# A change to a kernel

A Trainium2 kernel in raw Bass. Each change is traced through the code before it is run; then its result is given, and at the end why.

## The inputs

From the reference program:

~~~python
kernel_name = 'mk_flamingo_gated_d1_seqx_r8_055a3b'
~~~

The reference program's inputs, by name, type and shape:

~~~text
x: float32 [4, 256, 256]
ctx_2048: float32 [4, 256, 256]
g_xattn: float32 [1]
g_ffn: float32 [1]
L0_xattn_ln_w: float32 [256]
L0_xattn_ln_b: float32 [256]
L0_xattn_wq: float32 [2048, 256]
L0_xattn_wq_scale: float32 []
L0_xattn_q_in_scale: float32 [256]
L0_xattn_wqx: float32 [2048, 256]
L0_xattn_wqx_scale: float32 []
L0_xattn_qx_in_scale: float32 [256]
L0_xattn_wk: float32 [1024, 256]
L0_xattn_wk_scale: float32 []
L0_xattn_k_in_scale: float32 [256]
L0_xattn_wv: float32 [1024, 256]
L0_xattn_wv_scale: float32 []
L0_xattn_v_in_scale: float32 [256]
L0_xattn_w_kv_x: float32 [2048, 256]
L0_xattn_qln_w: float32 [128]
L0_xattn_qln_b: float32 [128]
L0_xattn_kln_w: float32 [128]
L0_xattn_kln_b: float32 [128]
L0_xattn_qxln_w: float32 [128]
L0_xattn_qxln_b: float32 [128]
L0_xattn_kxln_w: float32 [128]
L0_xattn_kxln_b: float32 [128]
L0_xattn_wproj: float32 [256, 4096]
L0_xattn_proj_w_scale: float32 []
L0_xattn_proj_in_scale: float32 []
L0_xattn_proj_smooth: float32 [4096]
L0_ffn_w_gate: float32 [256, 8]
L0_ffn_w1: float32 [8, 256, 512]
L0_ffn_w3: float32 [8, 256, 512]
L0_ffn_w2: float32 [8, 512, 256]
~~~

## The kernel

This version passes the check below. Parts that the changes do not touch are left out, as marked.

~~~python
from collections import namedtuple
from contextlib import ExitStack
import concourse.bass as bass
from concourse import mybir
P = 128
F32, F32R = mybir.dt.float32, mybir.dt.float32r
BF16, F16, I16 = mybir.dt.bfloat16, mybir.dt.float16, mybir.dt.int16
ALU = mybir.AluOpType
ACT = mybir.ActivationFunctionType
AX = mybir.AxisListType.X
EPS = 1e-5
FP8_MAX = 448.0
GRID = 2.0 ** -8
CLIP = FP8_MAX * GRID
ROUND7 = 1.5 * 2.0 ** 23 * 2.0 ** 7
ROWS = 1.5 * 2.0 ** 23 * P
C_LNW, C_LNB, C_INS, C_HLN, C_SMOOTH, C_SCAL = 0, 2, 4, 12, 20, 52
N_COLS = 60
S_WQ, S_WQX, S_WK, S_WV, S_PROJ, S_PIN, S_GX, S_GF = range(8)
# ... lines 20 to 28 stand in the diff
    KT = H // P
    ST = S // P
    D = P
    G = 8
    BLK = 8 * D
    NC_C = 6
    HC = 2 * S
    es = ExitStack()
    with es:
        def sb(name, shape, dt=F32):
            return es.enter_context(nc.sbuf_tensor(name, shape, dt))
        def sem(name):
            return es.enter_context(nc.semaphore(name))
        def bank(name):
            return es.enter_context(nc.psum_tensor(name, [P, 512], F32))
# ... lines 44 to 58 left out
        x1 = spare[:].rearrange("p (t h) -> p t h", t=NT)
# ... lines 60 to 66 left out
        wp_raw = sb("wp_raw", [P, 4, H])
        wp_ring = sb("wp_ring", [P, 2, 2, 4, H], F32R)
# ... lines 69 to 72 left out
        shared = sb("shared", [P, 2 * 2 * S + 3 * HC])
        qk = shared[:, 2 * 2 * S:]
# ... lines 75 to 82 left out
        probs = shared[:, 0:2 * 2 * S].rearrange("p (s t) -> p s t", s=2)
        pt_hi = sb("pt_hi", [P, ST * 2, S], F32R)
        pt_lo = sb("pt_lo", [P, ST * 2, S], F32R)
        y_bf = sb("y_bf", [P, 2, 2 * S], BF16)
        y16 = sb("y16", [P, 2, 2 * S], F16)
        cq = sb("cq", [P, 2, 2, 2 * S], F32R)
# ... lines 89 to 93 left out
        cols_loaded = sem("cols_loaded")
        x_loaded = [sem(f"x_loaded_{c}") for c in range(3)]
        ctx_loaded = [sem(f"ctx_loaded_{c}") for c in range(3)]
        w_loaded, wp_loaded = sem("w_loaded"), sem("wp_loaded")
        consts_ready, ln_stats, ln_chain, ln_rstd = sem("consts_ready"), sem("ln_stats"), sem("ln_chain"), sem("ln_rstd")
        z_ready, zt_done = sem("z_ready"), sem("zt_done")
        xq_y, xq_clip, xq_grid, xq_ready = sem("xq_y"), sem("xq_clip"), sem("xq_grid"), sem("xq_ready")
        first_centred = sem("first_centred")
        ln_shift_part, ln_shift = sem("ln_shift_part"), sem("ln_shift")
        ctx_hi_done, ctx_split = sem("ctx_hi_done"), sem("ctx_split")
        w_summed, w_centred = sem("w_summed"), sem("w_centred")
        w_hi_done, w_ready = sem("w_hi_done"), sem("w_ready")
        wp_hi_done, wp_ready = sem("wp_hi_done"), sem("wp_ready")
        pj_done, stats_ready, var_eps, rstd_ready, normq_done, normkv_done = (
            sem("pj_done"), sem("stats_ready"), sem("var_eps"), sem("rstd_ready"),
            sem("normq_done"), sem("normkv_done"))
        tq_done, aff_done, qhi_done, khi_done, ksplit_done, qsplit_done, xsplit_done = (
            sem("tq_done"), sem("aff_done"), sem("qhi_done"), sem("khi_done"), sem("ksplit_done"),
            sem("qsplit_done"), sem("xsplit_done"))
        scores_done, max_done, exp_done, rsum_ready, probs_ready = (
            sem("scores_done"), sem("max_done"), sem("exp_done"), sem("rsum_ready"), sem("probs_ready"))
        pt_done, pthi_done, ptlo_done = sem("pt_done"), sem("pthi_done"), sem("ptlo_done")
        pv_done, o_read, clip_done, grid_done, cq_done = (
            sem("pv_done"), sem("o_read"), sem("clip_done"), sem("grid_done"), sem("cq_done"))
        out_done, acc_read = sem("out_done"), sem("acc_read")
        gated, x_reloaded, x1_ready = sem("gated"), sem("x_reloaded"), sem("x1_ready")
        x1_stats, x1_mean, x1_eps, x1_rstd_ready = sem("x1_stats"), sem("x1_mean"), sem("x1_eps"), sem("x1_rstd_ready")
        xnt_turned, xnt_ready, logits_done, capped = sem("xnt_turned"), sem("xnt_ready"), sem("logits_done"), sem("capped")
        choice_chain, chosen_ready = sem("choice_chain"), sem("chosen_ready")
        act_gate, w_meaned, w_scales_ready = sem("act_gate"), sem("w_meaned"), sem("w_scales_ready")
        ones_set, inverted = sem("ones_set"), sem("inverted")
        pool_gate, sync_gate, var_eps0 = sem("pool_gate"), sem("sync_gate"), sem("var_eps0")
# ... lines 126 to 128 left out
        E = route.gate_w.shape[2]
        T_LANE, T_BEFORE = firsts[0], firsts[-1]
        xnT = [start[:, b * KT * S:(b + 1) * KT * S].rearrange("p (k t) -> p k t", k=KT) for b in range(B)]
# ... lines 132 to 157 left out
        block = es.enter_context(nc.Block())
# ... lines 159 to 162 left out
        def _(sp):
# ... lines 164 to 166 left out
            def load_w(g):
                for blk, src, at, n in ((0, wq_v, g * 2 * D, 2), (2, wq_v, g * 2 * D + 2 * G * D, 2),
                                        (4, wq_v, g * D + 4 * G * D, 1), (7, wq_v, g * D + 5 * G * D, 1),
                                        (5, wkv_v, g * D, 1), (6, wkv_v, g * D + G * D, 1)):
                    sp.dma_start(w_raw[:, :, blk * D:(blk + n) * D],
                                 src[:, :, bass.ds(at, n * D)]).then_inc(w_loaded, 16)
            def load_wp(g):
                for a in range(2):
                    sp.dma_start(wp_raw[:, 2 * a:2 * a + 2, :],
                                 wp_v[:, bass.ds(g * 2 + a * 2 * G, 2), :]).then_inc(wp_loaded, 16)
            def load_x(c):
                t = slice(*chunks[c])
                sp.dma_start(acc[:, t], x.rearrange("b (s p) h -> p (b s) h", p=P)[:, t]).then_inc(x_loaded[c], 16)
            def load_ctx(c):
                t = slice(chunks[c][0] * P, chunks[c][1] * P)
                sp.dma_start(ctx_raw[:, :, t], ctxT.rearrange("(k p) t -> p k t", p=P)[:, :, t]).then_inc(ctx_loaded[c], 16)
            load_x(0)
            sp.dma_start(col[:], cols).then_inc(cols_loaded, 16)
            sp.dma_start(ident[:], eye).then_inc(cols_loaded, 16)
# ... lines 186 to 191 left out
            load_wp(0)
            with sp.Fori(1, G) as g:
                sp.wait_ge(w_ready, g)
                sp.sem_inc(sync_gate, 1)
                load_w(g)
                sp.wait_ge(wp_ready, g)
                sp.sem_inc(sync_gate, 1)
                load_wp(g)
            sp.dma_start(route.gate_w[:], w_gate.rearrange("(k p) e -> p k e", p=P)).then_inc(route.gw_loaded, 16)
            sp.dma_start(route.table[:], tables).then_inc(route.gw_loaded, 16)
# ... lines 202 to 212 stand in the diff
                n = 2 * v + st if free is None else free
                t0 = (b * ST + st) * P
                if above(n, 0):
                    pe.wait_ge(normq_done, n)
                for typ, c0 in ((0, 0), (1, 2 * D)):
                    for i, (k, part) in enumerate(((0, 0), (0, 1), (1, 0), (1, 1))):
                        m = pe.matmul(to[:, c0:c0 + 2 * D], xq[:, typ, k, t0:t0 + P],
                                      w_ring[:, par, part, k, c0:c0 + 2 * D], start=i == 0, stop=i == 3)
                m.then_inc(pj_done, 1)
            def project_kv(v, par, b, st, to=pj_b, free=None):
# ... lines 223 to 226 left out
                for typ, c0, o0 in ((2, 4 * D, 0), (3, 7 * D, 3 * D)):
                    for i, (k, part) in enumerate(((0, 0), (0, 1), (1, 0), (1, 1))):
                        pe.matmul(to[:, o0:o0 + D], xq[:, typ, k, t0:t0 + P],
                                  w_ring[:, par, part, k, c0:c0 + D], start=i == 0, stop=i == 3)
                trio = [(k, c, part) for k in range(KT) for c, part in ((ctx_hi, 0), (ctx_hi, 1), (ctx_lo, 0))]
                for i, (k, c, part) in enumerate(trio):
                    m = pe.matmul(to[:, D:3 * D], c[:, k, t0:t0 + P], w_ring[:, par, part, k, 5 * D:7 * D],
                                  start=i == 0, stop=i == len(trio) - 1)
                m.then_inc(pj_done, 1)
            def scores(u, b, a, st):
# ... lines 237 to 244 left out
                kc = 2 * HC + a * S
                for h in range(2):
                    qc = a * HC + h * S + st * P
                    for i, (l, r) in enumerate(((qk_hi, qk_hi), (qk_hi, qk_lo), (qk_lo, qk_hi))):
                        m = pe.matmul(s_bank[st][:, h * S:(h + 1) * S], l[:, b % 2, qc:qc + P],
                                      r[:, b % 2, kc:kc + S], start=i == 0, stop=i == 2)
                m.then_inc(scores_done, 1)
            def turn_probs(u, a, st):
# ... lines 253 to 256 left out
                for kt in range(ST):
                    for h in range(2):
                        c = (kt * 2 + h) * P
                        m = pe.transpose(pt_bank[:, c:c + P], probs[:, st, h * S + kt * P:h * S + (kt + 1) * P], ident[:])
                m.then_inc(pt_done, 1)
            def turn_heads(u, b, i, to=hd_bank):
# ... lines 263 to 266 left out
                for j, blk in enumerate(((0, 1), (4, 5), (2, 3))[i]):
                    for st in range(ST):
                        c = (j * ST + st) * P
                        m = pe.transpose(to[:, c:c + P], qn[:, b % 2, st, blk * D:(blk + 1) * D], ident[:])
                m.then_inc(tq_done, 1)
            def values(u, b, a):
# ... lines 273 to 277 left out
                for i, (kt, l, r) in enumerate(trio):
# ... lines 279 to 282 left out
            def out_project(g, par, b, u, st):
# ... lines 284 to 290 left out
                for a in range(2):
                    for h in range(2):
                        for part in range(2):
                            m = pe.matmul(acc_bank[:, st * H:(st + 1) * H],
                                          cq[:, b % 2, a, h * S + st * P:h * S + (st + 1) * P],
                                          wp_ring[:, par, part, 2 * a + h, :], start=n == 0, stop=n == 7)
# ... lines 297 to 299 left out
            def turn_input(c):
# ... lines 301 to 303 left out
                for k in range(KT):
                    for j, t in enumerate(range(*chunks[c])):
                        to = t_bank[c][:, (k * 2 + j) * P:(k * 2 + j + 1) * P] if c < 2 else t_bank[k][:, j * P:(j + 1) * P]
                        m = pe.transpose(to, acc[:, t, k * P:(k + 1) * P], ident[:])
# ... lines 308 to 420 left out
            pe.wait_ge(route.gw_loaded, 32)
# ... lines 422 to 425 left out
            pe.wait_ge(route.tables_cast, 3)
# ... lines 427 to 434 left out
            pe.matmul(route.bank[:, 2 * NT * E:(2 * NT + 1) * E], route.ones[:], route.bias[:],
                      start=False, stop=True).then_inc(route.ranked, 1)
        @block.scalar
        def _(act):
# ... lines 439 to 495 left out
            act.activation(route.fgate[:], col[:, C_SCAL + S_GF:C_SCAL + S_GF + 1], ACT.Tanh).then_inc(route.f_gated, 1)
# ... lines 497 to 594 left out
            act.wait_ge(route.gw_loaded, 32)
            act.copy(route.before[:], route.table[:, T_BEFORE:T_BEFORE + P]).then_inc(route.tables_cast, 1)
# ... lines 597 to 613 left out
        def _(dve):
            def head_bc(r, n):
                return r.rearrange("p (n o) -> p n o", o=1).broadcast_to([P, n, D])
            def normalise_q(v, b, st, src=pj_a):
                dve.wait_ge(rstd_ready, 2 * v + st + 1)
                dve.tensor_tensor(qn[:, b % 2, st, 0:4 * D].rearrange("p (n d) -> p n d", d=D),
                                  src[:].rearrange("p (n d) -> p n d", d=D), head_bc(rstd[:, st, 0:4], 4),
                                  ALU.mult).then_inc(normq_done, 1)
            def normalise_kv(v, b, st, src=pj_b):
# ... lines 623 to 626 left out
                dve.tensor_tensor(v_lo[:, b, st, :], src[:, 2 * D:4 * D], v_hi[:, b, st, :].bitcast(F32),
                                  ALU.subtract).then_inc(normkv_done, 1)
            def split_heads(u, b, i):
# ... lines 630 to 636 left out
                dve.tensor_tensor(qk_lo[:, b % 2, c], qk[:, c], qk_hi[:, b % 2, c].bitcast(F32),
                                  ALU.subtract).then_inc((qsplit_done, ksplit_done, xsplit_done)[i], 1)
# ... lines 639 to 642 left out
            def row_sum(u, a, st):
                dve.wait_ge(exp_done, 4 * u + 2 * a + st + 1)
                dve.reciprocal(rsum[:, st, :], psumm[:, st, :]).then_inc(rsum_ready, 1)
            def probs_lo(u, a, st):
                dve.wait_ge(pthi_done, 4 * u + 2 * a + st + 1)
                c = slice(st * P, (st + 1) * P)
                dve.tensor_tensor(pt_lo[:, :, c], pt_bank[:].rearrange("p (n s) -> p n s", n=4),
                                  pt_hi[:, :, c].bitcast(F32), ALU.subtract).then_inc(ptlo_done, 1)
            def quantise(u, a):
# ... lines 652 to 657 left out
                dve.tensor_scalar(y16[:, a, :].bitcast(I16), y16[:, a, :].bitcast(I16), ROUND7, -ROUND7,
                                  ALU.add, ALU.add).then_inc(grid_done, 1)
            def accumulate(u, b):
# ... lines 661 to 664 left out
                else:
                    dve.tensor_tensor(a, acc_bank[:], a, ALU.add).then_inc(acc_read, 1)
            def x1_tiles(b):
# ... lines 668 to 671 left out
                for t in tiles:
                    dve.scalar_tensor_tensor(x1[:, t, :], acc[:, t, :], attn_gate[:, 0:1], x1[:, t, :],
                                             ALU.mult, ALU.add).then_inc(x1_ready, 1)
                for t in tiles:
                    dve.wait_ge(x1_ready, t + 1)
                    dve.bn_stats(x1_stat6[:, t, :], x1[:, t, :]).then_inc(x1_stats, 1)
# ... lines 678 to 680 left out
            def x1_normalise(b):
                dve.wait_ge(x1_rstd_ready, b + 1)
                for t in range(b * ST, (b + 1) * ST):
                    dve.tensor_scalar(acc[:, t, :], x1[:, t, :], x1_mv[:, t, 0:1], x1_rstd[:, t:t + 1],
                                      ALU.subtract, ALU.mult).then_inc(row_norm, 1)
            def sum_weights(g, k):
                dve.wait_ge(w_loaded, 16 * W_DMAS * (g + 1))
                dve.tensor_reduce(w_sum[:, k], w_raw[:, k, 0:NC_C * D].rearrange("p (n d) -> p n d", d=D), AX,
                                  ALU.add).then_inc(w_summed, 1)
                dve.wait_ge(w_summed, KT * g + (1 - k if g == 0 else k) + 1)
                dve.tensor_scalar(w_mean[:, k], w_sum[:, k], -1.0 / D, None, ALU.mult).then_inc(w_meaned, 1)
# ... lines 692 to 708 left out
            def row_stats(c):
                tiles = range(*chunks[c])
                dve.wait_ge(x_loaded[c], 16)
                for t in tiles:
                    dve.bn_stats(stat6[:, t, :], acc[:, t, :]).then_inc(ln_chain, 1)
# ... lines 714 to 726 left out
            def round_in(m):
                to = input_part(m)[2].bitcast(I16)
                dve.wait_ge(xq_clip, m + 1)
                dve.tensor_scalar(to, to, ROUND7, -ROUND7, ALU.add, ALU.add).then_inc(xq_grid, 1)
# ... lines 731 to 736 left out
            def ctx_rest(c):
                dve.wait_ge(ctx_hi_done, c + 1)
                t = slice(chunks[c][0] * P, chunks[c][1] * P)
                dve.tensor_tensor(ctx_lo[:, :, t], ctx_raw[:, :, t], ctx_hi[:, :, t].bitcast(F32),
                                  ALU.subtract).then_inc(ctx_split, 1)
            dve.memset(route.ones[:], 1.0).then_inc(route.tables_cast, 1)
            dve.memset(route.bias[:], (P - 1) / 2.0 / P).then_inc(route.tables_cast, 1)
# ... lines 744 to 816 left out
            dve.tensor_tensor(gate[:, 1:2], col[:, C_SCAL + S_PROJ:C_SCAL + S_PROJ + 1],
                              col[:, C_SCAL + S_PIN:C_SCAL + S_PIN + 1], ALU.mult).then_inc(gated, 1)
            dve.wait_ge(gated, 2)
            dve.tensor_tensor(attn_gate[:], gate[:, 0:1], gate[:, 1:2], ALU.mult).then_inc(gated, 1)
# ... lines 821 to 886 left out
            def link(m):
                chain[0] += 1
                m.then_inc(choice_chain, 1)
                dve.wait_ge(choice_chain, chain[0])
            def over_e(v, n):
                return v.rearrange("p (t o) -> p t o", o=1).broadcast_to([P, n, E])
            def choose(tiles, part):
                n, c = len(tiles), slice(tiles[0], tiles[-1] + 1)
                lanes = route.table[:, T_LANE:T_LANE + E].rearrange("p (o e) -> p o e", o=1).broadcast_to([P, n, E])
                dve.wait_ge(capped, part)
                for t in tiles:
                    m = dve.max(route.top[:, t, :], route.cap[:, t, :])
                link(m)
                for t in tiles:
                    m = dve.max_index(route.top_i[:, t, :], route.top[:, t, :], route.cap[:, t, :])
                link(m)
                link(dve.tensor_copy(route.top_f[:, c], route.top_i[:, c, 0:TOP]))
                for j in range(TOP):
                    m = dve.tensor_tensor(route.pick[:, j, c], lanes, over_e(route.top_f[:, c, j], n), ALU.is_equal)
                link(m)
                dve.tensor_tensor(route.chosen[:, c], route.pick[:, 0, c], route.pick[:, 1, c], ALU.add).then_inc(chosen_ready, 1)
# ... lines 908 to 918 left out
            dve.wait_ge(route.gw_loaded, 32)
            choose(range(NT - ST), 1)
            choose(range(NT - ST, NT), 2)
            dve.tensor_tensor(route.gap[:, :, 0:E], route.cap[:], over_e(route.top[:, :, 0], NT), ALU.subtract)
            dve.tensor_tensor(route.gap[:, :, E:E + TOP], route.top[:, :, 0:TOP],
                              route.top[:, :, 0:1].broadcast_to([P, NT, TOP]), ALU.subtract).then_inc(route.gap_ready, 1)
        @block.gpsimd
        def _(pool):
# ... lines 927 to 930 left out
            def power(v, st):
                n = 2 * v + st
                wait(stats_ready, n + 1)
                pool.tensor_scalar(rstd[:, st, 0:6], ssq[:, st, 0:6], EPS, 1.0, ALU.add, ALU.mult).then_inc(var_eps, 1)
                wait(var_eps, n + 1)
                pool.tensor_tensor(rstd[:, st, 0:6], rstd[:, st, 0:6], half[:, 0:6], ALU.pow).then_inc(rstd_ready, 1)
            def scale_probs(u, a, st):
                wait(rsum_ready, 4 * u + 2 * a + st + 1)
                for h in range(2):
                    c = slice(h * S, (h + 1) * S)
                    m = pool.tensor_scalar(probs[:, st, c], probs[:, st, c], rsum[:, st, h:h + 1], 1.0,
                                           ALU.mult, ALU.mult)
                m.then_inc(probs_ready, 1)
            def heads_hi(u, b, i):
                wait(aff_done, 3 * u + i + 1)
                c = slice(i // 2 * HC, (i // 2 + 1) * HC)
                pool.tensor_scalar(qk_hi[:, b % 2, c], qk[:, c], 1.0, 1.0, ALU.mult, ALU.mult).then_inc(qhi_done, 1)
            def widen(u, b, a):
# ... lines 949 to 951 left out
                pool.tensor_scalar(cq[:, b % 2, a, :], y16[:, a, :], 1.0 / GRID, 1.0, ALU.mult, ALU.mult)\
                    .then_inc(cq_done, 1)
            def x1_power(b):
                pool.wait_ge(x1_mean, (b + 1) * ST)
                r = x1_rstd[:, b * ST:(b + 1) * ST]
                pool.tensor_scalar(r, x1_mv[:, b * ST:(b + 1) * ST, 1], EPS, 1.0, ALU.add, ALU.mult).then_inc(x1_eps, 1)
                pool.wait_ge(x1_eps, b + 1)
                pool.tensor_tensor(r, r, half[:, 0:ST], ALU.pow).then_inc(x1_rstd_ready, 1)
            def wp_hi(g, par, a):
# ... lines 961 to 965 left out
                pool.tensor_scalar(wp_ring[:, par, 0, n], wp_raw[:, n], 1.0, 1.0, ALU.mult, ALU.mult).then_inc(wp_hi_done, 1)
            def wp_lo(g, par, a):
                wait(wp_hi_done, 2 * g + a + 1)
                n = slice(2 * a, 2 * a + 2)
                m = pool.tensor_tensor(wp_ring[:, par, 1, n], wp_raw[:, n], wp_ring[:, par, 0, n].bitcast(F32),
                                       ALU.subtract)
                if a == 1:
                    m.then_inc(wp_ready, 1)
            def row_power(c):
                t = slice(*chunks[c])
                pool.wait_ge(ln_stats, c + 1)
                pool.tensor_scalar(lnr[:, t], mv[:, t, 1], 1.0 + EPS, EPS * EPS, ALU.mult, ALU.add).then_inc(var_eps0, 1)
                pool.wait_ge(var_eps0, c + 1)
                pool.tensor_tensor(lnr[:, t], lnr[:, t], half[:, t], ALU.pow).then_inc(ln_rstd, 1)
            def row_shift():
                t = slice(*chunks[2])
                pool.wait_ge(ln_rstd, 3)
                pool.tensor_tensor(ln_mr[:, t], mv[:, t, 0], lnr[:, t], ALU.mult).then_inc(ln_shift_part, 1)
                pool.wait_ge(ln_shift_part, 1)
                pool.tensor_scalar(ln_mr[:, t], ln_mr[:, t], -1.0, 1.0, ALU.mult, ALU.mult).then_inc(ln_shift, 1)
            def centre_first():
                pool.wait_ge(w_meaned, 1)
                pool.wait_ge(w_scales_ready, 1)
                for n in range(NC_C):
                    w = w_raw[:, 1, n * D:(n + 1) * D]
                    pool.tensor_scalar(w, w, w_mean[:, 1, n:n + 1], w_scale[:, 1, n:n + 1], ALU.add, ALU.mult)
                w = w_raw[:, 1, 7 * D:8 * D]
                pool.tensor_scalar(w, w, w_scale[:, 1, 7:8], 1.0, ALU.mult, ALU.mult).then_inc(first_centred, 1)
            def widen_in(m):
                _, _, y, to = input_part(m)
                pool.wait_ge(xq_grid, m + 1)
                pool.tensor_scalar(to, y.rearrange("p (k t) -> p k t", k=to.shape[1]), 1.0 / GRID, 1.0,
                                   ALU.mult, ALU.mult).then_inc(xq_ready, 1)
# ... lines 999 to 1054 left out
                    widen(u - 1, b1, 1)
                scale_probs(u, 1, 0)
                if below(u + 2):
                    power(u + 2, 1)
                if prep:
                    if b >= 2:
                        wp_lo(g + 1, 1 - par, b - 2)
            steps(step)
            scale_probs(U - 1, 1, 1)
            widen(U - 1, B - 1, 0)
            x1_power(B - 3)
# ... lines 1066 to 1072 stand in the diff
    es = ExitStack()
    with es:
        def sb(name, shape, dt=F32):
            return es.enter_context(nc.sbuf_tensor(name, shape, dt))
        def sem(name):
            return es.enter_context(nc.semaphore(name))
        def bank(name):
            return es.enter_context(nc.psum_tensor(name, [P, 512], F32))
        table, top, pick, gap = route.table, route.top, route.pick, route.gap
        w1_sb = sb("w1_sb", [P, E, KT, I])
        w3_sb = sb("w3_sb", [P, E, KT, I])
        w2_sb = sb("w2_sb", [P, E, IT, H])
        total = sb("total", [P, NT])
        rows_of = sb("rows_of", [P, E])
        pairs = sb("pairs", [P, E, E])
        end_row = sb("end_row", [P, E])
        first_row = sb("first_row", [P, E])
        passed = sb("passed", [P, SLOTS, E])
        slot_f = sb("slot_f", [P, SLOTS])
        slot_expert = sb("slot_expert", [P, SLOTS], mybir.dt.int32)
        row = sb("row", [P, NT, E])
        row_pick = sb("row_pick", [P, TOP, NT, E])
        row_f = sb("row_f", [P, TOP, NT])
        prob = sb("prob", [P, NT, E + TOP])
        row_slot = sb("row_slot", [P, TOP * NT])
        row_place = sb("row_place", [P, TOP * NT])
        at_place = sb("at_place", [P, TOP * NT, P], BF16)
        at_slot = sb("at_slot", [P, TOP * NT, SLOTS], BF16)
        id_slot = sb("id_slot", [P, 2, TOP * NT, SLOTS], BF16)
        slot_token = sb("slot_token", [P, SLOTS], mybir.dt.uint32)
        factor = sb("factor", [P, TOP, NT])
        left = sb("left", [P, 2, TOP * NT])
        factor_part = sb("factor_part", [P, 3, TOP * NT], BF16)
# ... lines 1106 to 1111 stand in the diff
        hid = sb("hid", [P, 2, I])
        hidT = sb("hidT", [P, 2, I])
        y_sb = sb("y_sb", [P, 2, H])
        h1_bank = [bank("h1_0"), bank("h1_1")]
        h3_bank = [bank("h3_0"), bank("h3_1")]
        ht_bank, xt_bank = bank("ht_bank"), bank("xt_bank")
        y_bank = [route.bank, bank("y_1")]
        e_loaded, routed, exped, ranked = sem("e_loaded"), sem("routed"), sem("exped"), route.ranked
        sloted, pool_placed = sem("sloted"), sem("pool_placed")
        slots_known = sem("slots_known")
        slot_loaded = [sem("slot_loaded_0"), sem("slot_loaded_1")]
        placed, tokens_found, tokens_known = sem("placed"), sem("tokens_found"), sem("tokens_known")
# ... lines 1124 to 1130 stand in the diff
        block = es.enter_context(nc.Block())
        QUARTER = TOP * NT // 4
        def steps(eng, step):
            for n in range(3):
                step(n, n % 2)
            with eng.Fori(0, (SLOTS - 7) // 2) as pair:
                step(2 * pair + 3, 1)
                step(2 * pair + 4, 0)
            for n in range(SLOTS - 4, SLOTS):
                step(n, n % 2)
        def least(value, n):
            return not isinstance(value, int) or value >= n
        def loads(n, par):
            return 8 * (n - par) + 16
        @block.sync
        def _(sp):
            with sp.Fori(0, E) as e:
                sp.dma_start(w1_sb[:, bass.ds(e, 1)].rearrange("p e k i -> p (e k) i"),
                             w1[bass.ds(e, 1)].rearrange("e (k p) i -> p (e k) i", p=P)).then_inc(e_loaded, 16)
                sp.dma_start(w3_sb[:, bass.ds(e, 1)].rearrange("p e k i -> p (e k) i"),
                             w3[bass.ds(e, 1)].rearrange("e (k p) i -> p (e k) i", p=P)).then_inc(e_loaded, 16)
                sp.dma_start(w2_sb[:, bass.ds(e, 1)].rearrange("p e k i -> p (e k) i"),
                             w2[bass.ds(e, 1)].rearrange("e (k p) i -> p (e k) i", p=P)).then_inc(e_loaded, 16)
# ... lines 1154 to 1162 stand in the diff
                pe.wait_ge(slot_loaded[par], loads(n, par))
                if least(n, 1):
                    pe.wait_ge(xt_ready, n)
                for k in range(KT):
                    m = pe.transpose(xt_bank[:, k * P:(k + 1) * P], xs[:, par, k * P:(k + 1) * P], ident[:])
                m.then_inc(xt_done, 1)
            def hidden(n, par):
                e = pe.value_load(slot_expert[0:1, bass.ds(n, 1)], min_val=0, max_val=E - 1)
                pe.wait_ge(e_loaded, 48 * (e + 1))
                pe.wait_ge(xt_ready, n + 1)
                if least(n, 2):
                    pe.wait_ge(hid_ready, n - 1)
                for bk, w in ((h1_bank, w1_sb), (h3_bank, w3_sb)):
                    for k in range(KT):
                        m = pe.matmul(bk[par][:], xsT[:, par, k, :],
                                      w[:, bass.ds(e, 1), k, :].rearrange("p e i -> p (e i)"), start=k == 0, stop=k == KT - 1)
                    m.then_inc(h_done, 1)
            def turn_hidden(n, par):
# ... lines 1181 to 1183 left out
                for j in range(IT):
                    m = pe.transpose(ht_bank[:, j * P:(j + 1) * P], hid[:, par, j * P:(j + 1) * P], ident[:])
                m.then_inc(ht_done, 1)
            def down(n, par):
                e = pe.value_load(slot_expert[0:1, bass.ds(n, 1)], min_val=0, max_val=E - 1)
# ... lines 1189 to 1191 left out
                for j in range(IT):
                    m = pe.matmul(y_bank[par][:, 0:H], hidT[:, par, j * P:(j + 1) * P],
                                  w2_sb[:, bass.ds(e, 1), j, :].rearrange("p e i -> p (e i)"), start=j == 0, stop=j == IT - 1)
                m.then_inc(y_done, 1)
            pe.wait_ge(pool_placed, 1)
            for n in range(TOP * NT):
                if n % QUARTER == 0:
                    pe.wait_ge(placed, n // QUARTER + 1)
                for part in range(2):
                    m = pe.matmul(y_bank[1][:, 0:SLOTS], at_place[:, n, :], id_slot[:, part, n, :],
                                  start=n == 0 and part == 0, stop=n == TOP * NT - 1 and part == 1)
            m.then_inc(tokens_found, 1)
            pe.wait_ge(weighed, 1)
            for n in range(TOP * NT):
                for part in range(3):
# ... lines 1207 to 1215 stand in the diff
                    pe.wait_ge(scales_known, 1)
                    pe.wait_ge(tokens_known, 1)
                if not isinstance(n, int) or n + 2 < SLOTS:
                    turn_rows(n + 2, par)
                if not isinstance(n, int) or n + 1 < SLOTS:
                    hidden(n + 1, 1 - par)
                turn_hidden(n, par)
                if least(n, 1):
                    down(n - 1, 1 - par)
            steps(pe, step)
            down(SLOTS - 1, 0)
        @block.scalar
        def _(act):
            act.wait_ge(route.gap_ready, 1)
# ... lines 1230 to 1237 left out
            def step(n, par):
# ... lines 1239 to 1242 left out
                if not isinstance(n, int) or n + 2 < SLOTS:
# ... lines 1244 to 1250 left out
        def _(dve):
            chain = [0]
            def link(m):
                chain[0] += 1
                m.then_inc(routed, 1)
                dve.wait_ge(routed, chain[0])
            def over_e(v, n=NT):
                return v.rearrange("p (t o) -> p t o", o=1).broadcast_to([P, n, E])
            def over_rows(v, n=NT):
                return v.rearrange("p (o e) -> p o e", o=1).broadcast_to([P, n, E])
            def over_slots(v):
                return v.rearrange("p (n o) -> p n o", o=1).broadcast_to([P, TOP * NT, SLOTS])
            dve.wait_ge(ranked, 1)
            link(dve.tensor_scalar(rows_of[:], y_bank[0][:, 2 * NT * E:(2 * NT + 1) * E], ROWS, ROWS, ALU.add, ALU.subtract))
            link(dve.tensor_tensor(pairs[:], table[:, T_BEFORE8:T_BEFORE8 + E * E].rearrange("p (e f) -> p e f", f=E),
                                   over_rows(rows_of[:], E), ALU.mult))
            link(dve.tensor_reduce(first_row[:], pairs[:], AX, ALU.add))
            link(dve.scalar_tensor_tensor(row[:], y_bank[0][:, NT * E:2 * NT * E].rearrange("p (t e) -> p t e", e=E),
                                          -(P - 1) / 2.0, over_rows(first_row[:]), ALU.add, ALU.add))
            link(dve.tensor_tensor(row_pick[:].rearrange("p j t e -> p j (t e)"), pick[:].rearrange("p j t e -> p j (t e)"),
                                   row[:].rearrange("p (o t) e -> p o (t e)", o=1).broadcast_to([P, TOP, NT * E]), ALU.mult))
            link(dve.tensor_reduce(row_f[:].rearrange("p j t -> p (j t)"), row_pick[:].rearrange("p j t e -> p (j t) e"), AX, ALU.add))
            rows = row_f[:].rearrange("p j t -> p (j t)")
            link(dve.tensor_scalar(row_slot[:], rows, ROWS, ROWS, ALU.add, ALU.subtract))
            dve.tensor_tensor(at_slot[:], table[:, T_SLOT:T_SLOT + SLOTS].rearrange("p (o s) -> p o s", o=1)
                              .broadcast_to([P, TOP * NT, SLOTS]), over_slots(row_slot[:]), ALU.is_equal).then_inc(sloted, 1)
            link(dve.tensor_tensor(row_place[:], rows, row_slot[:], ALU.subtract))
            dve.tensor_scalar(off_place[:], row_place[:], -1.0, table[:, T_ROW:T_ROW + 1], ALU.mult, ALU.add).then_inc(sloted, 1)
            for n in range(0, TOP * NT, QUARTER):
                dve.tensor_tensor(at_place[:, n:n + QUARTER, :],
                                  table[:, T_PLACE:T_PLACE + P].rearrange("p (o r) -> p o r", o=1).broadcast_to([P, QUARTER, P]),
                                  row_place[:, n:n + QUARTER].rearrange("p (n o) -> p n o", o=1).broadcast_to([P, QUARTER, P]),
                                  ALU.is_equal).then_inc(placed, 1)
            link(dve.tensor_tensor(end_row[:], first_row[:], rows_of[:], ALU.add))
            link(dve.tensor_tensor(passed[:], over_rows(end_row[:], SLOTS),
                                   table[:, T_SLOT:T_SLOT + SLOTS].rearrange("p (s o) -> p s o", o=1).broadcast_to([P, SLOTS, E]),
                                   ALU.is_le))
            dve.wait_ge(tokens_found, 1)
            dve.tensor_scalar(slot_token[:], y_bank[1][:, 0:SLOTS], table[:, T_ROW:T_ROW + 1], NT * P + (P - 1) / 2.0,
                              ALU.add, ALU.add).then_inc(tokens_known, 1)
            dve.wait_ge(exped, 1)
            dve.wait_ge(route.f_gated, 1)
            link(dve.tensor_reduce(total[:], prob[:, :, 0:E], AX, ALU.add))
            link(dve.reciprocal(total[:], total[:]))
            link(dve.tensor_scalar(total[:], total[:], route.fgate[:, 0:1], None, ALU.mult))
            link(dve.tensor_tensor(factor[:], prob[:, :, E:E + TOP].rearrange("p t j -> p j t"),
                                   total[:].rearrange("p (o t) -> p o t", o=1).broadcast_to([P, TOP, NT]), ALU.mult))
            whole = factor[:].rearrange("p j t -> p (j t)")
            link(dve.tensor_copy(factor_part[:, 0, :], whole))
            link(dve.tensor_tensor(left[:, 0, :], whole, factor_part[:, 0, :], ALU.subtract))
            link(dve.tensor_copy(factor_part[:, 1, :], left[:, 0, :]))
            link(dve.tensor_tensor(left[:, 1, :], left[:, 0, :], factor_part[:, 1, :], ALU.subtract))
            link(dve.tensor_copy(factor_part[:, 2, :], left[:, 1, :]))
            for part in range(3):
                m = dve.tensor_tensor(scale_slot[:, part], at_slot[:], over_slots(factor_part[:, part, :]), ALU.mult)
            m.then_inc(weighed, 1)
            link(dve.tensor_reduce(slot_f[:], passed[:], AX, ALU.add))
            dve.tensor_scalar(slot_expert[:], slot_f[:], float(E - 1), None, ALU.min).then_inc(slots_known, 1)
# ... lines 1309 to 1314 stand in the diff
                    dve.wait_ge(scattered, 16 * (n - 1))
                dve.tensor_scalar(y_sb[:, par, :], y_bank[par][:, 0:H], row_scale[:, bass.ds(n, 1)], None,
                                  ALU.mult).then_inc(y_copied, 1)
            def step(n, par):
                dve.wait_ge(silu_done, n + 1)
                dve.wait_ge(h_done, 2 * n + 2)
                if least(n, 2):
                    dve.wait_ge(ht_done, n - 1)
# ... lines 1323 to 1328 stand in the diff
        def _(pool):
            pool.wait_ge(sloted, 1)
            pool.tensor_tensor(id_slot[:, 0], at_slot[:], table[:, T_TILE:T_TILE + TOP * NT].rearrange("p (n o) -> p n o", o=1)
                               .broadcast_to([P, TOP * NT, SLOTS]), ALU.mult)
            pool.wait_ge(sloted, 2)
            pool.tensor_tensor(id_slot[:, 1], at_slot[:], off_place[:].rearrange("p (n o) -> p n o", o=1)
                               .broadcast_to([P, TOP * NT, SLOTS]), ALU.mult).then_inc(pool_placed, 1)
            pool.wait_ge(route.hat_stored, 32)
            pool.wait_ge(tokens_known, 1)
            def load(n, par):
                if n >= 2:
# ... lines 1340 to 1354 stand in the diff
                if n >= 1:
                    scatter(n - 1, (n - 1) % 2)
            scatter(SLOTS - 1, (SLOTS - 1) % 2)
def slot_count(tokens, experts):
    return (2 * tokens + experts * (P - 1)) // P
def block_kernel(nc, x, ctxT, wT, wkvT, wpT, cols, eye, w_gate, w1, w3, w2, tables, out):
# ... lines 1361 to 1367 stand in the diff
    with es:
        def sb(name, shape, dt=F32):
            return es.enter_context(nc.sbuf_tensor(name, shape, dt))
        acc = sb("acc", [P, T, H])
        attn_gate = sb("attn_gate", [P, 1])
        ident = sb("ident", [P, P])
        col = sb("col", [P, N_COLS])
        half = sb("half", [P, 8])
# ... lines 1376 to 1391 stand in the diff
        firsts.append(at)
        at += width
    return firsts
def tables(np, tokens, experts):
    middle = np.arange(P) - (P - 1) / 2.0
    earlier = np.tril(np.ones((experts, experts), np.float32), -1)
    flat = [np.arange(experts), earlier.ravel(), np.arange(slot_count(tokens, experts)) * P,
            np.tile(np.arange(0, tokens, P), 2) - tokens, middle]
    same = np.tile(np.concatenate(flat).astype(np.float32), (P, 1))
    return np.concatenate([same, middle.astype(np.float32)[:, None], np.triu(np.ones((P, P), np.float32), 1)], axis=1)
def kernel(**inputs):
# ... lines 1403 to 1409 left out
    def spread(v):
        return np.broadcast_to(v.reshape(1, 1), (P, 1))
    cols = np.concatenate(
# ... lines 1413 to 1415 left out
        + [spread(a[n]) for n in ("wq_scale", "wqx_scale", "wk_scale", "wv_scale", "proj_w_scale", "proj_in_scale",
                                  "g_xattn", "g_ffn")], axis=1)
    arrays = {
        "x": i["x"],
        "ctxT": i["ctx_2048"].reshape(-1, i["x"].shape[-1]).T,
        "wT": np.concatenate([a[n].T for n in ("wq", "wqx", "wk", "wv")], axis=1),
# ... lines 1422 to 1426 left out
        "w1": i["L0_ffn_w1"],
        "w3": i["L0_ffn_w3"],
        "w2": i["L0_ffn_w2"],
        "tables": tables(np, i["x"].shape[0] * i["x"].shape[1], i["L0_ffn_w1"].shape[0]),
# ... lines 1431 to 1433 left out
    args = [nc.dram_tensor(k, v.shape, mybir.dt.from_np(v.dtype), kind="ExternalInput").ap() for k, v in arrays.items()]
    out = nc.dram_tensor("out", i["x"].shape, F32, kind="ExternalOutput").ap()
# ... lines 1436 to 1438 left out
~~~

## The check

Each version is built for the chip and then run in the instruction-level simulator with its race detector on. The run must end, and the outputs must be finite and agree with the reference within bounds. A version can fail by a data race, a semaphore race, a deadlock, NaN or inf, wrong values, a read of memory that it has not written, or a refusal by the build. The simulator fills memory that was never written with NaN and refuses most reads of bytes that still belong to an earlier tile. The race detector takes semaphore waits and drains, with what follows from them, as order. Queue order serves between TensorE's matmuls and transposes, except in the row-tile case below; on another engine it does not order a compute instruction's write after an earlier compute instruction's read, whatever the distance. It also counts as data races, when nothing orders them, two engines on one PSUM bank and 32-partition quadrant, reads included; two matmuls from different row tiles of one tiling mode into one bank and quadrant; and two Pool instructions in which different Q7 cores both read or both write the same 16 partitions, the cores being counted from each operand's start partition. A wait on an engine's compute instruction covers its earlier compute instructions. Most reads of SBUF or PSUM bytes last written under another tensor's name are refused, padding included.

## Change 1, to the kernel above

~~~diff
--- before.py
+++ after.py
@@ -20,9 +20,9 @@
 CAP = 30.0
 TOP = 2
 Route = namedtuple("Route", "gate_w table ones before bias cap top top_i top_f pick chosen gap fgate bank "
-                            "gw_loaded hat_stored sums_begun tables_cast f_gated gap_ready ranked")
+                            "no_row row_cleared gw_loaded hat_stored sums_begun tables_cast f_gated gap_ready ranked")
 def attention(nc, x, ctxT, wT, wkvT, wpT, cols, eye, w_gate, tables, firsts, acc, attn_gate, ident, col, half, spare, row_norm,
-              route, x_hat, row_sum):
+              route, x_hat, out):
     B, S, H = x.shape
     T = B * S
     NT = T // P
@@ -202,11 +202,11 @@
             sp.wait_ge(w_ready, G)
             sp.dma_start(x1, x.rearrange("b (s p) h -> p (b s) h", p=P)).then_inc(x_reloaded, 16)
             sp.wait_ge(row_norm, NT)
-            hat_rows, sum_rows = (d.rearrange("(t p) h -> p t h", p=P) for d in (x_hat, row_sum))
+            hat_rows = x_hat.rearrange("(t p) h -> p t h", p=P)
             sp.dma_start(hat_rows[:, 0:NT], acc[:]).then_inc(route.hat_stored, 16)
-            sp.dma_start(hat_rows[:, NT:NT + 1], acc[:, 0:1]).then_inc(route.hat_stored, 16)
-            sp.dma_start(sum_rows[:, 0:NT], x1).then_inc(route.sums_begun, 16)
-            sp.dma_start(sum_rows[:, NT:NT + 1], x1[:, 0:1]).then_inc(route.sums_begun, 16)
+            sp.wait_ge(route.row_cleared, 1)
+            sp.dma_start(hat_rows[:, NT:NT + 1], route.no_row[:]).then_inc(route.hat_stored, 16)
+            sp.dma_start(out.rearrange("b (s p) h -> p (b s) h", p=P), x1).then_inc(route.sums_begun, 16)
         @block.tensor
         def _(pe):
             def project_q(v, par, b, st, to=pj_a, free=None):
@@ -1066,7 +1066,8 @@
             x1_power(B - 2)
             widen(U - 1, B - 1, 1)
             x1_power(B - 1)
-def experts(nc, w1, w3, w2, firsts, out, acc, ident, route, x_hat, row_sum, SLOTS):
+            pool.memset(route.no_row[:], 0.0).then_inc(route.row_cleared, 1)
+def experts(nc, w1, w3, w2, firsts, out, acc, ident, route, x_hat, SLOTS):
     NT, H = acc.shape[1:]
     E, _, I = w1.shape
     KT, IT = H // P, I // P
@@ -1106,6 +1107,19 @@
         off_place = sb("off_place", [P, TOP * NT])
         scale_slot = sb("scale_slot", [P, 3, TOP * NT, SLOTS], BF16)
         row_scale = sb("row_scale", [P, SLOTS])
+        chosen = route.chosen
+        last_start = sb("last_start", [P, E])
+        late = sb("late", [P, E])
+        in_last = sb("in_last", [P, E], BF16)
+        over = sb("over", [P, E])
+        fill_place = sb("fill_place", [P, E])
+        fill_off = sb("fill_off", [P, E])
+        fill_at_slot = sb("fill_at_slot", [P, E, SLOTS], BF16)
+        fill_id = sb("fill_id", [P, 2, E, SLOTS], BF16)
+        fill_at_place = sb("fill_at_place", [P, E, P], BF16)
+        row_out = sb("row_out", [P, SLOTS])
+        wrap = sb("wrap", [P, SLOTS])
+        slot_out = sb("slot_out", [P, SLOTS], mybir.dt.uint32)
         xs = sb("xs", [P, 2, H])
         xsT = sb("xsT", [P, 2, KT, P])
         act_h = sb("act_h", [P, 2, I])
@@ -1124,7 +1138,9 @@
         xt_done, xt_ready = sem("xt_done"), sem("xt_ready")
         h_done, silu_done, hid_ready, ht_done, ht_ready, y_done, y_copied = (
             sem("h_done"), sem("silu_done"), sem("hid_ready"), sem("ht_done"), sem("ht_ready"), sem("y_done"), sem("y_copied"))
-        stored, scattered = sem("stored"), sem("scattered")
+        scattered = sem("scattered")
+        last_known, last_ranked, fill_known, fill_found, out_known = (
+            sem("last_known"), sem("last_ranked"), sem("fill_known"), sem("fill_found"), sem("out_known"))
         weighed, scales_found, scales_known = sem("weighed"), sem("scales_found"), sem("scales_known")
         expert_gate = sem("expert_gate")
         T_LANE, T_BEFORE8, T_SLOT, T_TILE, T_PLACE, T_ROW, T_BEFORE = firsts
@@ -1154,9 +1170,6 @@
                 sp.wait_ge(e_loaded, 48 * (e + 1))
                 sp.sem_inc(expert_gate, 1)
             sp.wait_ge(scattered, 16 * SLOTS)
-            sp.dma_start(out.rearrange("b s h -> (b s) h").rearrange("(p r) h -> p (r h)", p=P),
-                         row_sum[0:NT * P].rearrange("(p r) h -> p (r h)", p=P)).then_inc(stored, 16)
-            sp.wait_ge(stored, 16)
         @block.tensor
         def _(pe):
             def turn_rows(n, par):
@@ -1207,9 +1220,21 @@
                     m = pe.matmul(y_bank[0][:, 0:SLOTS], at_place[:, n, :], scale_slot[:, part, n, :],
                                   start=n == 0 and part == 0, stop=n == TOP * NT - 1 and part == 2)
             m.then_inc(scales_found, 1)
+            def rank_last():
+                pe.wait_ge(last_known, 1)
+                pe.matmul(y_bank[1][:, SLOTS:SLOTS + E], route.before[:], in_last[:], start=True, stop=True).then_inc(last_ranked, 1)
+            def find_fill():
+                pe.wait_ge(fill_known, 1)
+                for t in range(E):
+                    for part in range(2):
+                        m = pe.matmul(y_bank[1][:, SLOTS:2 * SLOTS], fill_at_place[:, t, :], fill_id[:, part, t, :],
+                                      start=t == 0 and part == 0, stop=t == E - 1 and part == 1)
+                m.then_inc(fill_found, 1)
             pe.wait_ge(slots_known, 1)
+            rank_last()
             turn_rows(0, 0)
             hidden(0, 0)
+            find_fill()
             turn_rows(1, 1)
             def step(n, par):
                 if isinstance(n, int) and n == 0:
@@ -1309,6 +1334,36 @@
             dve.wait_ge(scales_found, 1)
             dve.tensor_copy(row_scale[:], y_bank[0][:, 0:SLOTS]).then_inc(scales_known, 1)
             dve.wait_ge(scales_known, 1)
+            def last_rows():
+                tokens = [v[:].rearrange("p t e -> p (t e)")[:, 0:E * E:E + 1] for v in (chosen, row)]
+                link(dve.tensor_scalar(last_start[:], end_row[:], -float(P), None, ALU.add))
+                link(dve.scalar_tensor_tensor(late[:], last_start[:], -(P - 1) / 2.0, tokens[1], ALU.add, ALU.is_le))
+                dve.tensor_tensor(in_last[:], late[:], tokens[0], ALU.mult).then_inc(last_known, 1)
+                dve.tensor_tensor(over[:], y_bank[0][:, 2 * NT * E:2 * NT * E + E], rows_of[:], ALU.subtract)
+                dve.tensor_tensor(fill_at_slot[:], table[:, T_SLOT:T_SLOT + SLOTS].rearrange("p (o s) -> p o s", o=1).broadcast_to([P, E, SLOTS]),
+                                  last_start[:].rearrange("p (e o) -> p e o", o=1).broadcast_to([P, E, SLOTS]), ALU.is_equal)
+            def fill_places():
+                dve.wait_ge(last_known, 1)
+                dve.wait_ge(last_ranked, 1)
+                link(dve.scalar_tensor_tensor(fill_place[:], y_bank[1][:, SLOTS:SLOTS + E], -1.0, over[:], ALU.mult, ALU.add))
+                link(dve.scalar_tensor_tensor(fill_place[:], in_last[:], float(NT * P), fill_place[:], ALU.mult, ALU.add))
+                link(dve.tensor_scalar(fill_place[:], fill_place[:], table[:, T_ROW:T_ROW + 1], (P + 1) / 2.0, ALU.add, ALU.add))
+                link(dve.tensor_scalar(fill_off[:], fill_place[:], -1.0, table[:, T_ROW:T_ROW + 1], ALU.mult, ALU.add))
+                for part, v in enumerate((table[:, T_TILE:T_TILE + E], fill_off[:])):
+                    dve.tensor_tensor(fill_id[:, part], fill_at_slot[:], v.rearrange("p (e o) -> p e o", o=1).broadcast_to([P, E, SLOTS]),
+                                      ALU.mult)
+            def fill_table():
+                for e in range(0, E, QUARTER):
+                    m = dve.tensor_tensor(fill_at_place[:, e:e + QUARTER, :],
+                                          table[:, T_PLACE:T_PLACE + P].rearrange("p (o r) -> p o r", o=1).broadcast_to([P, QUARTER, P]),
+                                          fill_place[:, e:e + QUARTER].rearrange("p (e o) -> p e o", o=1).broadcast_to([P, QUARTER, P]),
+                                          ALU.is_equal)
+                m.then_inc(fill_known, 1)
+            def out_rows_known():
+                dve.wait_ge(fill_found, 1)
+                link(dve.tensor_tensor(row_out[:], y_bank[1][:, SLOTS:2 * SLOTS], slot_token[:], ALU.add))
+                link(dve.tensor_scalar(wrap[:], row_out[:], float(NT * P), -float(NT * P), ALU.is_ge, ALU.mult))
+                dve.tensor_tensor(slot_out[:], row_out[:], wrap[:], ALU.add).then_inc(out_known, 1)
             def take_y(n, par):
                 dve.wait_ge(y_done, n + 1)
                 if least(n, 2):
@@ -1323,6 +1378,10 @@
                 dve.tensor_tensor(hid[:, par, :], h3_bank[par][:], act_h[:, par, :], ALU.mult).then_inc(hid_ready, 1)
                 if least(n, 1):
                     take_y(n - 1, 1 - par)
+            last_rows()
+            fill_places()
+            fill_table()
+            out_rows_known()
             steps(dve, step)
             take_y(SLOTS - 1, 0)
         @block.gpsimd
@@ -1340,15 +1399,17 @@
                     pool.wait_ge(xt_done, n - 1)
                 pool.indirect_dma_start(xs[:, par, :], None, x_hat,
                                         bass.IndirectOffsetOnAxis(ap=slot_token[:, n:n + 1], axis=0)).then_inc(slot_loaded[par], 16)
+            out_rows = out.rearrange("b s h -> (b s) h")
             def scatter(n, par):
                 pool.wait_ge(y_copied, n + 1)
                 if n >= 1:
                     pool.wait_ge(scattered, 16 * n)
-                pool.indirect_dma_start(row_sum, bass.IndirectOffsetOnAxis(ap=slot_token[:, n:n + 1], axis=0),
+                pool.indirect_dma_start(out_rows, bass.IndirectOffsetOnAxis(ap=slot_out[:, n:n + 1], axis=0),
                                         y_sb[:, par, :], None, compute_op=ALU.add).then_inc(scattered, 16)
             for n in range(4):
                 load(n, n % 2)
-            pool.wait_ge(route.sums_begun, 32)
+            pool.wait_ge(route.sums_begun, 16)
+            pool.wait_ge(out_known, 1)
             for n in range(SLOTS):
                 if n + 4 < SLOTS:
                     load(n + 4, n % 2)
@@ -1361,7 +1422,6 @@
     B, S, H = x.shape
     slots = slot_count(B * S, w1.shape[0])
     x_hat = nc.dram_tensor("x_hat", [B * S + P, H], F32).ap()
-    row_sum = nc.dram_tensor("row_sum", [B * S + P, H], F32).ap()
     T, E = B * S // P, w1.shape[0]
     firsts = table_columns(E, slots, TOP * T)
     es = ExitStack()
@@ -1376,16 +1436,16 @@
         spare = sb("spare", [P, T * H])
         row_norm = es.enter_context(nc.semaphore("row_norm"))
         route = Route(
-            gate_w=sb("gate_w", [P, H // P, E]), table=sb("table", [P, tables.shape[1]]), ones=sb("ones", [P, P], BF16),
+            no_row=sb("no_row", [P, 1, H]), gate_w=sb("gate_w", [P, H // P, E]), table=sb("table", [P, tables.shape[1]]), ones=sb("ones", [P, P], BF16),
             before=sb("before", [P, P], BF16), bias=sb("bias", [P, E], BF16), cap=sb("cap", [P, T, E]), top=sb("top", [P, T, 8]),
             top_i=sb("top_i", [P, T, 8], mybir.dt.uint32), top_f=sb("top_f", [P, T, TOP]), pick=sb("pick", [P, TOP, T, E]),
             chosen=sb("chosen", [P, T, E], BF16), gap=sb("gap", [P, T, E + TOP]), fgate=sb("fgate", [P, 1]),
             bank=es.enter_context(nc.psum_tensor("route_bank", [P, 512], F32)),
-            **{n: es.enter_context(nc.semaphore(n)) for n in ("gw_loaded", "hat_stored", "sums_begun", "tables_cast", "f_gated",
+            **{n: es.enter_context(nc.semaphore(n)) for n in ("row_cleared", "gw_loaded", "hat_stored", "sums_begun", "tables_cast", "f_gated",
                                                               "gap_ready", "ranked")})
         attention(nc, x, ctxT, wT, wkvT, wpT, cols, eye, w_gate, tables, firsts, acc, attn_gate, ident, col, half, spare, row_norm,
-                  route, x_hat, row_sum)
-        experts(nc, w1, w3, w2, firsts, out, acc, ident, route, x_hat, row_sum, slots)
+                  route, x_hat, out)
+        experts(nc, w1, w3, w2, firsts, out, acc, ident, route, x_hat, slots)
 def table_columns(experts, slots, rows):
     at, firsts = 0, []
     for width in (experts, experts * experts, slots, rows, P, 1, P):
~~~

### Trace

1. Hunks in the diff's order.
   - `Route` gains `no_row` and `row_cleared`; `attention` takes `out` in place of `row_sum`.
   - SP stores x1 straight into `out` (`sums_begun` now one DMA, 16) and stores `no_row` into the last 128 rows of `x_hat`.
   - Pool memsets `no_row`; `experts` loses `row_sum`.
   - New SBUF: `last_start`, `late`, `in_last`, `over`, `fill_*`, `row_out`, `wrap`, `slot_out`.
   - Semaphore `stored` goes; `last_known`, `last_ranked`, `fill_known`, `fill_found`, `out_known` come.
   - SP's final copy goes.
   - PE gains `rank_last` (`y_bank[1]` columns SLOTS:SLOTS+E) and `find_fill` (columns SLOTS:2*SLOTS).
   - DVE gains `last_rows`, `fill_places`, `fill_table`, `out_rows_known`.
   - Pool scatters into `out` by `slot_out`, after `sums_begun` 16 and `out_known` 1.
   - `row_sum` is no longer allocated.

2. Sizes. The bank arithmetic and the two-way `b >= 2` schedule fit S=256, H=256, B=4, so NT=8. The diagonal slice `[:, 0:E*E:E+1]` of `[t, e]` fits E=8: indices 0, 9, ..., 63, eight elements. SLOTS = (2048+1016)//128 = 23, QUARTER = 4. These sizes are inferred, but the step loops (0..2, eight pairs 3..18, then 19..22) agree with them.

3. Is `no_row` written before it is stored? Pool runs `pool.memset(...).then_inc(route.row_cleared, 1)` and SP runs `sp.wait_ge(route.row_cleared, 1)` first. Shapes are [P,1,H] on both sides. `hat_stored` still reaches 32 from two DMAs. Pool's memset waits on nothing from this store, so there is no cycle. `wait_ge(row_norm, NT)` covers the earlier DVE writes of x1, so the store into `out` reads finished rows.

4. Does the padding map to distinct rows of `out`? Indices inside one accumulating scatter must be unique, as the Trainium skill's "DMA: Bandwidth & Descriptors" states: a duplicate keeps only one addend.
   - `over` = count + 63.5 − rows_of = 63.5 − pad.
   - With `before[k,m]` = 1 for m>k, `rank_last` gives L(q), the number of in-last tokens before q.
   - `fill_place` = over − L + (q−63.5) + 64.5 = 64.5 − pad + r, with r = q − L. For r = 0..pad−1 this runs up to 63.5, the centred value of place 127.
   - In-last tokens get +1024 and match nothing.
   - Tile e has at least pad tokens outside the last slot, since at most 128−pad tokens are in that slot.

5. Does the index come out right? `fill_off` = q − p for a matching place. Tile start − 1024 plus q − p plus `slot_token` (1024 + p) gives 128e + q. Values in ±127 and multiples of 128 up to 1024 are exact in BF16. An expert with count 0 has pad 0, so its places start at 64.5 and match nothing, even when `last_start` hits the preceding expert's slot. A wholly empty slot gives 1024+p, and `wrap` makes it p: 128 distinct rows, each adding zero, because `x_hat` holds zeros there and the scale is zero. The arithmetic closes.

6. PSUM. `rank_last` writes `y_bank[1]` after `last_known`, which DVE raises after its `slot_token` read of that bank. DVE reads L after `last_ranked`; `find_fill` waits `fill_known`, raised after that read; `row_out` reads after `fill_found`. `down(1, 1)` comes after a later `hid_ready`. `over` reads `y_bank[0]` columns 128:136: `scales_found` is behind it, the scale matmuls wrote only 0:23 and clear bits, not data. `down(0, 0)` overwrites those columns only after `turn_hidden(0)`, which needs the `hid` that DVE makes later. No conflict appears here. `over` has one PSUM input, which is legal.

7. Deadlock? PE waits `slots_known`, then `last_known`; DVE reaches `last_rows` after `scales_found`, which PE has already raised. PE then runs `turn_rows(0, 0)` on load 0, then `hidden(0, 0)`. Its `xt_ready` comes from no printed DVE line; the ACT lines are left out. `find_fill` follows and releases DVE. Pool's load 2 needs `xt_done` 1, load 3 needs 2, and PE gives the second in `turn_rows(1, 1)` after `find_fill`. Pool then waits `out_known`. No cycle shows.

8. Scatters. The first follows `sums_begun` 16 and `out_known` 1; scatter n waits `scattered` 16*n, so the accumulates are serial. SP's last wait is `scattered, 16 * SLOTS`. The removed `stored` wait went with the removed DMA.

9. DVE read after write, one operand at a time.
   - `last_start`: linked. `late`: linked. `in_last`: `wait_ge(last_known, 1)`.
   - `fill_at_slot`: the links in `fill_places` are later DVE instructions that are waited on, so they cover it. `fill_off`, `fill_place`: linked.
   - `fill_id`: PE waits `fill_known`, raised by a later DVE instruction. `row_out`, `wrap`: linked. `slot_token`: many links since.
   - `over`: written by `dve.tensor_tensor(over[:], ...)` with no increment, issued after the instruction that raises `last_known`. Is its completion covered before `link(dve.scalar_tensor_tensor(fill_place[:], ..., over[:], ...))`?

10. The waits between are `last_known` 1 and `last_ranked` 1. The first is met by `in_last`, which precedes `over`, so it covers only what came before. The second comes from a PE matmul that depended on `in_last` alone. The next linked DVE instruction is the reader itself. `fill_at_slot`, between them, has no increment either. Thus no semaphore chain runs from the write of `over` to its read.

11. Does queue order rescue it? The Trainium skill's "VectorE: DVE Perf Modes" warns that the per-instruction drain does not make a same-engine read-after-write safe, and reports that one intervening DVE operation removed the stale read on silicon. `fill_at_slot` is such an operation, so stale values on the chip are unlikely. The check, though, takes waits and explicit drains as order, with queue order serving TensorE. The kernel's own `dve.wait_ge(scales_known, 1)`, guarding a `row_scale` that is read only later in `take_y`, follows the same discipline. The suspicion does not close.

12. Space. The experts part grows by about 4 KiB per partition (`fill_at_place` 2 KiB, `fill_id` 736 B, `fill_at_slot` 368 B, the rest small) and `no_row` by 1 KiB. The total cannot be formed, as allocations are left out.

13. Weighing. Values, PSUM reuse, scatter order and the wait graph close on the printed lines. The single open place is `over`, written and read on DVE with no wait covering the write on any schedule. A data race reported on `over` is the forecast; the doubt left is whether the detector accepts the intervening DVE instruction as order.

Verdict before the run: it fails with a data race (chance of passing: 32 in 100).

### Result

The version failed with a data race.

~~~text
RaceCondition: Single-core race (core 0)
READ(over) without proper synchronization with prior op WRITE(over) which is DVE instruction #1209, but this READ is only synchronized with DVE instructions through #1208.
Prior Instruction I-11655 : DVE TensorTensor out=[dt.float32@over_set:[[8, 128], [1, 8]]] in=[dt.float32@route_bank_set+128:[[512, 128], [1, 8]], dt.float32@rows_of_set:[[8, 128], [1, 8]]] op=AluOpType.subtract 
Current Instruction I-11659 : DVE TensorScalarPtr wait:S[last_ranked]>=1 out=[dt.float32@fill_place_set:[[8, 128], [1, 8]]] in=[dt.float32@y_1_set+23:[[512, 128], [1, 8]], -1, dt.float32@over_set:[[8, 128], [1, 8]]] op0=AluOpType.mult reverse0=False op1=AluOpType.add reverse1=False apply_transpose=False is_tensor_scalar_addr=False is_scalar_tensor_tensor=True is_tensor_tensor_scan=False negate_second_output=False  update:S[routed]++1
~~~

## Trying a fix

Step 9 found this fault and step 10 its missing chain. In the message, #1209 is the unsignalled write of `over`; the `fill_place` read is ordered only through #1208, `in_last`, by `last_known`. Issuing `over` before that signalling instruction lets the existing wait cover both.

~~~diff
--- before.py
+++ after.py
@@ -1339,6 +1339,6 @@
                 link(dve.tensor_scalar(last_start[:], end_row[:], -float(P), None, ALU.add))
                 link(dve.scalar_tensor_tensor(late[:], last_start[:], -(P - 1) / 2.0, tokens[1], ALU.add, ALU.is_le))
+                dve.tensor_tensor(over[:], y_bank[0][:, 2 * NT * E:2 * NT * E + E], rows_of[:], ALU.subtract)
                 dve.tensor_tensor(in_last[:], late[:], tokens[0], ALU.mult).then_inc(last_known, 1)
-                dve.tensor_tensor(over[:], y_bank[0][:, 2 * NT * E:2 * NT * E + E], rows_of[:], ALU.subtract)
                 dve.tensor_tensor(fill_at_slot[:], table[:, T_SLOT:T_SLOT + SLOTS].rearrange("p (o s) -> p o s", o=1).broadcast_to([P, E, SLOTS]),
                                   last_start[:].rearrange("p (e o) -> p e o", o=1).broadcast_to([P, E, SLOTS]), ALU.is_equal)
~~~

`fill_places` waits for `last_known` before it reads `over`, and that wait now covers its write. `scales_found` still orders the read of `y_bank[0]`. No semaphore count or allocation changes. `fill_at_slot` is already covered by the first links in `fill_places`, and the other new DVE operands have waits. The left-out ACT lines and total SBUF space leave some risk of a hidden second fault, but a pass is the likelier result. Chance of passing: 88 in 100.

The patched version passed the check.

The run confirms that moving `over` before `in_last` removes the reported race and that no second fault stops this check; the patched version was not run on a chip. The patch cures the fault: `last_known` is now raised by an instruction issued after the write of `over`, so the wait on it covers that write. What it gives up is that write's place behind the signal, where it could overlap `rank_last`.

## Why change 1 failed

The rule comes from the check's statement: a wait on an engine's compute instruction covers its earlier compute instructions, and queue order serves between TensorE's matmuls and transposes, except in the row-tile case, not on DVE. Before the change `over` did not exist, and most of the DVE chain went through `link`, which waits on the instruction it wraps and so covers the earlier ones too.

On a chip harm is unlikely. The Trainium skill's "VectorE: DVE Perf Modes" says the drain does not make a same-engine read-after-write safe, but reports that one intervening DVE operation removed the stale read. That is a measurement, not a guarantee, and this version was not run on a chip.

The trace in hindsight. The forecast was right. Steps 9 and 10 decided it, and they hold.

The message confirms sizes inferred in step 2: `route_bank_set+128` is 2*NT*E, `y_1_set+23` gives SLOTS = 23, and the eight-element rows give E = 8. It also settles the doubt left in step 13, since the intervening DVE instruction does not count as order for the checker.

Step 7 on `xt_ready` and step 12 on the space total rest partly on left-out lines. The pass of the patched version supports their outcome, and the values of steps 4 and 5, in the simulator only.

To carry over. When an unincremented DVE instruction is added after one that signals, check that before each reader stands a wait that depends on a compute instruction's increment at or after the write or on a drain after it, or, for a reader on DVE itself, an explicit drain after the write. A round trip through PE covers DVE only up to the instruction that raised the signal.
